# A change to a kernel

A Trainium2 kernel in raw Bass. Each change is traced through the code before it is run; then its result is given, and at the end why.

## The inputs

From the reference program:

~~~python
kernel_name = 'mk_perceiver_d1_seqx_r2_f9faf3'
~~~

The reference program's inputs, by name, type and shape:

~~~text
x: float32 [16, 64, 512]
ctx_1024: float32 [16, 512, 512]
L0_xattn_Wq: float32 [512, 1024]
L0_xattn_bq: float32 [1024]
L0_xattn_Wk: float32 [512, 1024]
L0_xattn_bk: float32 [1024]
L0_xattn_Wv: float32 [512, 1024]
L0_xattn_bv: float32 [1024]
L0_xattn_Wo: float32 [1024, 512]
L0_xattn_bo: float32 [512]
L0_xattn_ln_gamma: float32 [512]
L0_xattn_ln_beta: float32 [512]
L0_attn_Wq: float32 [512, 512]
L0_attn_bq: float32 [512]
L0_attn_Wk: float32 [512, 512]
L0_attn_bk: float32 [512]
L0_attn_Wv: float32 [512, 512]
L0_attn_bv: float32 [512]
L0_attn_Wo: float32 [512, 512]
L0_attn_bo: float32 [512]
L0_ffn_W1: float32 [8, 512, 2048]
L0_ffn_b1: float32 [8, 2048]
L0_ffn_W2: float32 [8, 2048, 512]
L0_ffn_b2: float32 [8, 512]
L0_ffn_Wr: float32 [512, 8]
L0_ffn_br: float32 [8]
~~~

## The kernel

This version passes the check below. Parts that the changes do not touch are left out, as marked.

~~~python
from contextlib import ExitStack
import numpy as np
import concourse.bass as bass
from concourse import mybir
F32 = mybir.dt.float32
F32R = mybir.dt.float32r
BF16 = mybir.dt.bfloat16
U32 = mybir.dt.uint32
I32 = mybir.dt.int32
ALU = mybir.AluOpType
ACT = mybir.ActivationFunctionType
AX = mybir.AxisListType.X
KB = 1024
P = 128
def perceiver_block(nc, a, out):
    B, TB, D = 16, 64, 512
    T = B * TB
    NT = T // P
    KD = D // P
# ... lines 20 to 24 left out
    H2, HD2 = 16, 32
    E, HID = 8, 2048
    NI = HID // P
    EPS = 1e-5
    SCALE1 = HD1 ** -0.5
    SCALE2 = HD2 ** -0.5
    with ExitStack() as stack:
        base = -(-nc.sbuf_base // 64) * 64
        def place(name, kb, shape, dt=F32):
            return nc.alloc_sbuf_tensor_at(name, shape, dt, offset=base + int(kb * KB))
        psum = stack.enter_context(nc.psum_tensor("psum", [P, 8, 512], F32))
        bank = [psum[:, i, :] for i in range(8)]
        small_at = [0]
        def small(name, shape, dt=F32):
            kb = small_at[0]
            n = int(np.prod(shape[1:])) * (2 if dt == BF16 else 4)
            small_at[0] += -(-n // 32) / 32
            assert small_at[0] <= 3
            return place(name, kb, shape, dt)
# ... lines 44 to 50 left out
        rstd = small("rstd", [P, NT])
        nmr = small("nmr", [P, NT])
        bst = small("bst", [P, 4, 6])
        mv2 = small("mv2", [P, 4, 2])
# ... lines 55 to 61 stand in the diff
        maskc = small("maskc", [P, NT, E], BF16)
        c0 = 3
# ... lines 64 to 80 left out
        x1 = place("x1", c0 + 32, [P, NT, D])
# ... lines 82 to 87 left out
        nxall = place("nxall", c0, [P, 2 * KD, T], F32R)
        Wa = [[place(f"Wa{w}{i}", o + 16 + 16 * w + 8 * i, [P, KD, D], F32R) for i in range(2)] for w in range(4)]
        s0 = c0 + 48
        absb = [place(f"absb{w}", s0 + 2 * w, [P, D]) for w in range(4)]
        cosb = place("cosb", s0 + 8, [P, D])
        sinb = place("sinb", s0 + 10, [P, D])
        nx2 = place("nx2", s0 + 12, [P, D])
        wrp = place("wrp", s0 + 14, [P, KD, P])
        r0 = s0 + 16
        x2c = place("x2c", s0 + 20, [P, KD, P])
# ... lines 98 to 111 stand in the diff
        SLOTS = E * T
        table = nc.dram_tensor("route_table", (2 * SLOTS, 2), U32).ap()
        x2n_dram = nc.dram_tensor("x2n_rows", (T + CH * P, D), F32).ap()
        before = place("before", r0, [P, P], BF16)
# ... lines 116 to 138 left out
        def sem(name):
            return stack.enter_context(nc.semaphore(name))
        def split_pairs(lhs, rhs):
            return [p for (lh, ll), (rh, rl) in zip(lhs, rhs) for p in ((lh, rh), (lh, rl), (ll, rh))]
        def pair(x, *idx):
            return (x[0][idx], x[1][idx])
        def wide(v):
            return v.unsqueeze(2).to_broadcast([P, 8, TB])
# ... lines 147 to 150 left out
        w12 = a["W12"]
        L_WQ, L_CTX0, L_WV, L_WK, L_CTX, L_WO, L_WA, L_E = 0, 4, 6, 10, 14, 44, 48, 56
# ... lines 153 to 156 left out
        def w_load(q, i):
            return L_E + q * NI + i
# ... lines 159 to 171 left out
        pT_psum, pT_done, o_psum, o_done = (sem(n) for n in ("pT_psum", "pT_done", "o_psum", "o_done"))
        c_vectors_in = sem("c_vectors_in")
        xr_loaded = [sem(f"xr_loaded{r}") for r in range(2)]
        oT_hi, oT_lo, c_res, c_bias, c_beta = (sem(n) for n in ("oT_hi", "oT_lo", "c_res", "c_bias", "c_beta"))
# ... lines 176 to 189 stand in the diff
        spares_in, e_in, count_psum, count_done = sem("spares_in"), sem("e_in"), sem("count_psum"), sem("count_done")
        listed = [sem(f"listed{e_}") for e_ in range(E)]
        gathered = sem("gathered")
        xgT_psum, xgT_hi, xgT_lo = sem("xgT_psum"), sem("xgT_hi"), sem("xgT_lo")
# ... lines 194 to 202 left out
        def d_on(i, k):
            return 0 <= i - k < NT
        def ahead(i):
            return range(4 * (i - NT), 4 * (i - NT) + 4) if NT <= i < NT + 2 else ()
        def sync_program(sp):
            def fetch(n, src):
                r = raw_of[n]
                dst = raw[r][:] if len(src.shape) == 2 else raw[r][:].rearrange("p (a b) -> p a b", a=src.shape[1])
                if raw_turn[n]:
                    sp.wait_ge(split_done[r], raw_turn[n])
                sp.dma_start(dst, src).then_inc(raw_loaded[r], 16)
# ... lines 214 to 245 left out
            for t in range(NT):
                w, c = divmod(t, 2)
                src = a[("aWq", "aWk", "aWv", "aWo")[w]].rearrange("(k p) n -> p k n", p=P)
                fetch(L_WA + t, src[:, 2 * c:2 * c + 2, :])
                if t == 1:
# ... lines 251 to 254 left out
                    sp.dma_start(brb[:], a["br"].partition_broadcast(P)).then_inc(r_in, 16)
                    sp.wait_ge(router_zero, 1)
                    sp.dma_start(wrp[:, :, 0:E], a["Wr"].rearrange("(k p) e -> p k e", p=P)).then_inc(r_in, 16)
                if t + 1 < NT:
# ... lines 259 to 296 stand in the diff
                if i == 13:
                    sp.wait_ge(out_seeded, SEEDS)
                fetch(w_load(0, i), w12[0, i])
# ... lines 300 to 308 left out
        def store_seed(sp, t):
            sp.wait_ge(acc_done, t + 1)
            sp.dma_start(out[t * P:(t + 1) * P, :], x1[:, t, :]).then_inc(out_seeded, 16)
            if t < CH:
                sp.dma_start(out[T + t * P:T + (t + 1) * P, :], x1[:, t, :]).then_inc(out_seeded, 16)
        SEEDS = 16 * (NT + CH)
        def tensor_program(pe):
            def products(dst, pairs):
                for n, (l, r) in enumerate(pairs):
                    mm = pe.matmul(dst, l, r, start=n == 0, stop=n == len(pairs) - 1)
                return mm
            def transposes(dst, srcs):
                for n, s in enumerate(srcs):
                    mm = pe.transpose(dst[:, n * P:(n + 1) * P], s, ident[:])
                return mm
            def loaded(*loads):
                for n in loads:
                    pe.wait_ge(split_done[raw_of[n]], raw_turn[n] + 1)
# ... lines 327 to 413 left out
            def c_product(t):
# ... lines 415 to 420 left out
                products(bank[r], split_pairs([pair(oT[r], slice(None), j) for j in range(NJ)],
                                              [pair(Wo, slice(None), j) for j in range(NJ)])).then_inc(c_psum, 1)
            def c_normal(t):
                pe.wait_ge(nx_done, t + 1)
# ... lines 425 to 495 stand in the diff
                if t:
                    pe.wait_ge(acc_done, t)
                transposes(bank[7], [nx2[:, k * P:(k + 1) * P] for k in range(KD)]).then_inc(x2T_psum, 1)
            def logits(t):
                if t == 0:
                    pe.wait_ge(r_in, 32)
                pe.wait_ge(x2T_done, t + 1)
                products(bank[7][:, 0:P], [(x2c[:, k, :], wrp[:, k, :]) for k in range(KD)]).then_inc(lg_psum, 1)
            def seed_turn(t):
                pe.wait_ge(route_step, 9 * t + 9)
                pe.wait_ge(slot_step, 7 * t + 1)
                if t == NT - 1:
                    pe.wait_ge(count_done, 2)
                pe.transpose(bank[7][0:E, 0:P], entry_w[:, t, :, 1], ident[:]).then_inc(wT_psum, 1)
            def rank(t):
                if t == 0:
                    pe.wait_ge(e_in, 96)
                pe.wait_ge(route_step, 9 * t + 5)
                pe.wait_ge(seen, t + 1)
                pe.matmul(bank[7][:, 256:256 + E], before[:], maskb[:, t, :], start=True, stop=False)
                pe.matmul(bank[7][:, 256:256 + E], ones[:], maskc[:, t, :], start=False, stop=True).then_inc(rank_psum, 1)
# ... lines 517 to 530 stand in the diff
                    if t:
                        pe.wait_ge(p2T_done, 2 * (t - 1) + w + 1)
                    elif w == 0:
# ... lines 534 to 579 stand in the diff
            mm.then_inc(count_psum, 1)
            seed_turn(NT - 1)
            seed(NT - 1)
# ... lines 583 to 590 left out
            def up(q, i, width):
# ... lines 592 to 595 left out
                if n >= 3:
# ... lines 597 to 603 stand in the diff
                                     [(rows[0][:, k], rows[1][:, k]) for k in range(KD)])).then_inc(h_psum, 1)
            def down(q, i, width):
# ... lines 606 to 608 left out
                if i == 0 and q:
# ... lines 610 to 616 stand in the diff
                                       start=i == 0 and m == 0, stop=i == NI - 1 and m == 2)
                mm.then_inc(y_psum, 1)
# ... lines 619 to 643 left out
        def vector_program(v):
# ... lines 645 to 743 left out
            def shift(ring, pow_done, n, done):
                m, r = mv2[:, ring, :], rstd2[:, ring, :]
                v.wait_ge(pow_done, n + 1)
                v.scalar_tensor_tensor(r[:, 1:2], m[:, 0:1], -1.0, r[:, 0:1], ALU.mult, ALU.mult).then_inc(done, 1)
            def c_scale(t):
# ... lines 749 to 756 left out
                row_stats(x1[:, t, :], 2 + r, x1_stat, t, (x1_done, t + 1))
            def nxT_low(t):
# ... lines 759 to 764 stand in the diff
                    v.wait_ge(d_vectors_in, 96)
# ... lines 766 to 780 stand in the diff
                    oT_low(t + 1)
                if 0 <= t - 2 < NT:
# ... lines 783 to 790 stand in the diff
                    v.wait_ge(c_bias, t + 1)
# ... lines 792 to 814 stand in the diff
                v.wait_ge(lg_psum, t + 1)
                if t:
                    v.wait_ge(route_step, first)
# ... lines 818 to 836 left out
            def take_rank(t):
                v.wait_ge(rank_psum, t + 1)
                if t:
                    v.wait_ge(slot_step, 7 * t)
                v.tensor_copy(rank_i[:], bank[7][:, 256:256 + E]).then_inc(slot_step, 1)
            def list_rows(t):
# ... lines 843 to 856 left out
                v.tensor_tensor(slot[:, t, :], slot_f[:], spare[:, t, :], ALU.add).then_inc(slot_step, 1)
            def take_seed(t):
# ... lines 859 to 916 stand in the diff
            v.tensor_copy(count[:, 0:E], bank[7][:, 272:272 + E]).then_inc(count_done, 1)
            v.tensor_reduce(count[:, E:E + 1], bank[7][:, 272:272 + E], AX, ALU.max).then_inc(count_done, 1)
            list_rows(NT - 1)
            take_seed(NT - 1)
            def rows_low(q, c):
                src = bank[7].rearrange("p (k z) -> p k z", k=KD)
                hi, lo = (x[:, :, c * P:(c + 1) * P] for x in xgT[q % 2])
# ... lines 924 to 928 left out
            def job(q, width, more):
                for i in range(NI + LAG + 1):
                    n = NI * q + i
                    if i < NI:
                        hi, lo = (x[:, 0:width] for x in hs[n % 3])
# ... lines 934 to 966 left out
        def scalar_program(s):
# ... lines 968 to 1093 left out
                    residual(t + 1)
            def slot_left(i):
# ... lines 1096 to 1117 stand in the diff
                    s.wait_ge(lg_psum, NT)
                    s.wait_ge(x2T_psum, NT)
                    s.wait_ge(x2n_stored, 16 * NT)
                    s.wait_ge(rope_done, 2 * NT)
                    s.wait_ge(qkT_psum, 2 * NT)
            def split_ahead(i, part):
# ... lines 1124 to 1202 stand in the diff
                if c == 0 and q >= 2:
                    s.wait_ge(h_psum, NI * (q - 1))
                elif c == 0:
# ... lines 1206 to 1267 left out
        def gpsimd_program(g):
# ... lines 1269 to 1273 left out
            def power(x, done, ready, n):
                g.wait_ge(ready, n)
                g.tensor_tensor(x, x, mhalf[:, 0:x.shape[1]], ALU.pow).then_inc(done, 1)
# ... lines 1277 to 1304 left out
            for t in range(NT + 2):
                if t < NT:
                    w, c = divmod(t, 2)
# ... lines 1308 to 1321 stand in the diff
                    power(rstd2[:, t % 2, 0:1], ya_pow, ya_stat, 3 * t + 3)
            def list_rows(t, experts):
# ... lines 1324 to 1329 left out
            def split_ahead(i, part):
# ... lines 1331 to 1362 stand in the diff
                            table[T * e_:T * (e_ + 1), :].rearrange("(p c) two -> p (c two)", p=P)).then_inc(listed[e_], 16)
# ... lines 1364 to 1405 left out
            with g.If(rows_of[E] > WIDE):
# ... lines 1407 to 1415 stand in the diff
        block.vector(vector_program)
        block.scalar(scalar_program)
        block.gpsimd(gpsimd_program)
def rope_tables():
# ... lines 1420 to 1424 left out
    sin = np.zeros((128, hd), np.float32)
# ... lines 1426 to 1448 left out
def kernel(**inputs):
# ... lines 1450 to 1452 left out
    E, D, HID = g["L0_ffn_W1"].shape
    cols = lambda v: np.ascontiguousarray(v.reshape(-1, 128).T)
    cos, sin = rope_tables()
# ... lines 1456 to 1473 left out
    rows = g["x"].shape[0] * g["x"].shape[1]
# ... lines 1475 to 1478 left out
~~~

## The check

Each version is built for the chip and then run in the instruction-level simulator with its race detector on. The run must end, and the outputs must be finite and agree with the reference within bounds. A version can fail by a data race, a semaphore race, a deadlock, NaN or inf, wrong values, a read of memory that it has not written, or a refusal by the build. The simulator fills memory that was never written with NaN and refuses most reads of bytes that still belong to an earlier tile. The race detector takes semaphore waits and drains, with what follows from them, as order. Queue order serves between TensorE's matmuls and transposes, except in the row-tile case below; on another engine it does not order a compute instruction's write after an earlier compute instruction's read, whatever the distance. It also counts as data races, when nothing orders them, two engines on one PSUM bank and 32-partition quadrant, reads included; two matmuls from different row tiles of one tiling mode into one bank and quadrant; and two Pool instructions in which different Q7 cores both read or both write the same 16 partitions, the cores being counted from each operand's start partition. A wait on an engine's compute instruction covers its earlier compute instructions. Most reads of SBUF or PSUM bytes last written under another tensor's name are refused, padding included.

## Change 1, to the kernel above

~~~diff
--- before.py
+++ after.py
@@ -55,7 +55,7 @@
         rstd2 = small("rstd2", [P, 4, 2])
         mhalf = small("mhalf", [P, 2])
         smn, ssum, srec = (small(n, [P, 3]) for n in ("smn", "ssum", "srec"))
-        mx2, sm2, rc2 = (small(n, [P, 2, 8]) for n in ("mx2", "sm2", "rc2"))
+        mx2, nm2, sm2, rc2 = (small(n, [P, 2, 8]) for n in ("mx2", "nm2", "sm2", "rc2"))
         brb = small("brb", [P, E])
         rt = small("rt", [P, 6, E])
         maskb = small("maskb", [P, NT, E], BF16)
@@ -98,14 +98,11 @@
         qk = [place(f"qk{w}", s0 + 22 + 2 * w, [P, D]) for w in range(2)]
         rtmp = [place(f"rtmp{w}", s0 + 26 + 2 * w, [P, D]) for w in range(2)]
         vn = [place(f"vn{r}", s0 + 30 + 2 * r, [P, D]) for r in range(2)]
-        kT2 = [place(f"kT2{r}", s0 + 34 + 2 * r, [P, KD, P]) for r in range(2)]
+        qT2 = place("qT2", s0 + 34, [P, KD, P])
+        kT2 = place("kT2", s0 + 36, [P, KD, P])
         P2 = [place(f"P2{r}", s0 + 38 + 2 * r, [P, 8, TB]) for r in range(2)]
         PT2 = [place(f"PT2{r}", s0 + 42 + 2 * r, [P, D]) for r in range(2)]
-        s1 = o
-        qbd2 = [place(f"qbd2{r}", s1 + 8 * r, [P, 2, 8, P]) for r in range(2)]
         s2 = o + 80
-        Vbd = [place(f"Vbd{r}", s2 + 4 * r, [P, 2, 4, P]) for r in range(2)]
-        o2f = place("o2f", s2 + 8, [P, 4, P])
         o2 = [place(f"o2{i}", s2 + 10 + 2 * i, [P, 4, P], F32R) for i in range(2)]
         NARROW, MIDDLE, WIDE = 256, 384, 512
         CH = WIDE // P
@@ -176,14 +173,13 @@
         c_psum, c_sum, ya_stat, ya_pow, c_norm = (sem(n) for n in ("c_psum", "c_sum", "ya_stat", "ya_pow", "c_norm"))
         x1_done, x1_stat, x1_pow, x1_shift = (sem(n) for n in ("x1_done", "x1_stat", "x1_pow", "x1_shift"))
         nx_done, nxT_psum, nxT_hi, nxT_lo = (sem(n) for n in ("nx_done", "nxT_psum", "nxT_hi", "nxT_lo"))
-        d_vectors_in, r_in, router_zero, d_zero = (sem(n) for n in ("d_vectors_in", "r_in", "router_zero", "d_zero"))
+        d_vectors_in, r_in, router_zero = (sem(n) for n in ("d_vectors_in", "r_in", "router_zero"))
         qkv_psum, qk_done, rope_sin, rope_cos, rope_done = (sem(n) for n in ("qkv_psum", "qk_done", "rope_sin", "rope_cos", "rope_done"))
         v2_done = sem("v2_done")
-        vbd_loaded = [sem(f"vbd_loaded{r}") for r in range(2)]
-        qkT_psum, qbd2_done, kT2_done = sem("qkT_psum"), sem("qbd2_done"), sem("kT2_done")
-        s2_psum, s2_max, s2_shift, s2_exp, s2_sum, p2_done = (sem(n) for n in ("s2_psum", "s2_max", "s2_shift", "s2_exp", "s2_sum", "p2_done"))
-        p2T_psum, p2T_done, o2_psum, o2_copy, o2_hi, o2_lo = (sem(n) for n in ("p2T_psum", "p2T_done", "o2_psum", "o2_copy", "o2_hi", "o2_lo"))
-        x1_bias, d_psum, x2_done, x2_stat, x2_pow, x2_shift = (sem(n) for n in ("x1_bias", "d_psum", "x2_done", "x2_stat", "x2_pow", "x2_shift"))
+        qkT_psum, qT2_done, kT2_done = sem("qkT_psum"), sem("qT2_done"), sem("kT2_done")
+        s2_psum, s2_max, s2_exp, s2_recip, p2_done = (sem(n) for n in ("s2_psum", "s2_max", "s2_exp", "s2_recip", "p2_done"))
+        p2T_psum, p2T_done, o2_psum, o2_hi, o2_lo = (sem(n) for n in ("p2T_psum", "p2T_done", "o2_psum", "o2_hi", "o2_lo"))
+        x1_bias, d_psum, x2_done, x2_stat, x2_pow = (sem(n) for n in ("x1_bias", "d_psum", "x2_done", "x2_stat", "x2_pow"))
         e_norm, x2n_stored, x2T_psum, x2T_done, lg_psum = (sem(n) for n in ("e_norm", "x2n_stored", "x2T_psum", "x2T_done", "lg_psum"))
         route_step, route_exp, seen, rank_psum, slot_step = (sem(n) for n in ("route_step", "route_exp", "seen", "rank_psum", "slot_step"))
         wT_psum, wT_done, seed_psum, acc_done, out_seeded = (sem(n) for n in ("wT_psum", "wT_done", "seed_psum", "acc_done", "out_seeded"))
@@ -259,38 +255,22 @@
                     residual(t + 1)
             for i in range(3):
                 fetch(w_load(0, i), w12[0, i])
-            for i in range(NT + 3):
+            for i in range(NT + 2):
                 if i == 1:
                     sp.wait_ge(x1_done, NT)
                     sp.wait_ge(c_psum, NT)
                     sp.wait_ge(nxT_psum, NT)
                     for dst, name in ((b2s, "b2"), (before, "before"), (ones, "ones"), (entry, "entry"), (slot_base, "slot_base"), (spare, "spare")):
                         sp.dma_start(dst[:], a[name]).then_inc(e_in, 16)
-                if i == NT + 1:
-                    sp.wait_ge(e_norm, NT)
-                    sp.dma_start(x2n_dram[(NT - 1) * P:NT * P, :], nx2[:]).then_inc(x2n_stored, 16)
+                if d_on(i, 3):
+                    store_seed(sp, i - 3)
                 for n in ahead(i)[0:2]:
                     fetch(w_load(0, n + 3), w12[0, n + 3])
-                if d_on(i, 0):
-                    t, r = i, i % 2
-                    sp.wait_ge(v2_done, t + 1)
-                    sp.wait_ge(d_zero, 4)
-                    if t >= 2:
-                        sp.wait_ge(o2_psum, 2 * (t - 2) + 2)
-                    for b2 in range(2):
-                        for j2 in range(2):
-                            sp.dma_start(Vbd[r][64 * j2:64 * j2 + 64, b2, :, 64 * j2:64 * j2 + 64],
-                                         vn[r][64 * b2:64 * b2 + 64, :].rearrange("p (j z) -> p j z", j=4)[:, :, 64 * j2:64 * j2 + 64]
-                                         ).then_inc(vbd_loaded[r], 16)
-                for n in ahead(i)[2:3]:
-                    fetch(w_load(0, n + 3), w12[0, n + 3])
-                if d_on(i, 3) and i - 3 < NT - 1:
-                    store_seed(sp, i - 3)
-                if d_on(i, 2) and i < NT + 1:
+                if d_on(i, 2):
                     t = i - 2
                     sp.wait_ge(e_norm, t + 1)
                     sp.dma_start(x2n_dram[t * P:(t + 1) * P, :], nx2[:]).then_inc(x2n_stored, 16)
-                for n in ahead(i)[3:4]:
+                for n in ahead(i)[2:4]:
                     fetch(w_load(0, n + 3), w12[0, n + 3])
             store_seed(sp, NT - 1)
             for i in range(11, NI):
@@ -425,71 +405,55 @@
                 if t >= 2:
                     pe.wait_ge(nxT_lo, t - 1)
                 transposes(bank[2 + t % 2], [nxc[:, k * P:(k + 1) * P] for k in range(KD)]).then_inc(nxT_psum, 1)
-            def score_pairs(t, b2):
-                r = t % 2
-                return [(bank[5 + b2][:, j * TB:(j + 1) * TB], qbd2[r][:, b2, j, :], kT2[r][:, j // 2, b2 * TB:(b2 + 1) * TB])
-                        for j in range(8)]
-            def d_products(w, t, ts):
-                big, narrow = [], []
-                if t is not None:
-                    rows = slice(t * P, (t + 1) * P)
-                    big = split_pairs([(nxall[:, k, rows], nxall[:, KD + k, rows]) for k in range(KD)],
-                                      [pair(Wa[w], slice(None), k) for k in range(KD)])
-                    pe.wait_ge(nxT_lo, t + 1)
-                    if t == 0:
-                        loaded(L_WA + 2 * w, L_WA + 2 * w + 1)
-                    if w == 0 and t == 0:
-                        pe.wait_ge(c_sum, NT - 1)
-                    elif w == 0 and t == 1:
-                        pe.wait_ge(qk_done, 1)
-                    elif w == 0:
-                        pe.wait_ge(qk_done, 2 * (t - 1) + 1)
-                        if t >= 3:
-                            pe.wait_ge(x2_done, t - 2)
-                    elif w == 1 and t == 0:
-                        pe.wait_ge(c_sum, NT)
-                    elif w == 1:
-                        pe.wait_ge(qk_done, 2 * (t - 1) + 2)
-                        if t >= 2:
-                            pe.wait_ge(o2_copy, 4 * (t - 1))
-                    elif t == 0:
+            def project(t, w):
+                rows = slice(t * P, (t + 1) * P)
+                pe.wait_ge(nxT_lo, t + 1)
+                if t == 0:
+                    loaded(L_WA + 2 * w, L_WA + 2 * w + 1)
+                    if w < 2:
+                        pe.wait_ge(c_sum, NT - 1 + w)
+                    else:
                         pe.wait_ge(nxT_lo, NT - 1)
-                    else:
-                        pe.wait_ge(v2_done, t)
-                        if t >= 2:
-                            pe.wait_ge(o2_copy, 4 * (t - 1))
-                if ts is not None:
-                    narrow = score_pairs(ts, w)
-                    pe.wait_ge(qbd2_done, 4 * ts + 4)
-                    pe.wait_ge(kT2_done, ts + 1)
-                    if ts:
-                        pe.wait_ge(s2_shift, 2 * (ts - 1) + w + 1)
-                for n in range(max(len(big), len(narrow))):
-                    if n < len(big):
-                        mm = pe.matmul(bank[w], *big[n], start=n == 0, stop=n == len(big) - 1)
-                        if n == len(big) - 1:
-                            mm.then_inc(qkv_psum, 1)
-                    if n < len(narrow):
-                        mm = pe.matmul(*narrow[n], start=True, stop=True)
-                        if n == len(narrow) - 1:
-                            mm.then_inc(s2_psum, 1)
+                elif w == 0:
+                    pe.wait_ge(qk_done, 2 * t - 1)
+                    if t >= 2:
+                        pe.wait_ge(o2_lo, t - 1)
+                elif w == 1:
+                    pe.wait_ge(qk_done, 2 * t)
+                    if t >= 2:
+                        pe.wait_ge(x2_done, t - 1)
+                else:
+                    pe.wait_ge(v2_done, t)
+                products(bank[w], split_pairs([(nxall[:, k, rows], nxall[:, KD + k, rows]) for k in range(KD)],
+                                              [pair(Wa[w], slice(None), k) for k in range(KD)])).then_inc(qkv_psum, 1)
+            def d_scores(t):
+                pe.wait_ge(qT2_done, t + 1)
+                pe.wait_ge(kT2_done, t + 1)
+                for pair_of in range(2):
+                    if t:
+                        pe.wait_ge(s2_exp, 2 * (t - 1) + pair_of + 1)
+                for g in range(4):
+                    for b2 in range(2):
+                        at = (2 * g + b2) * TB
+                        cols = slice(b2 * TB, (b2 + 1) * TB)
+                        for h in (0, 2, 1, 3):
+                            rows = slice(32 * h, 32 * h + 32)
+                            mm = pe.matmul(bank[5 + h // 2][64 * (h % 2):64 * (h % 2) + 64, at:at + TB], qT2[rows, g, cols], kT2[rows, g, cols],
+                                           start=True, stop=True)
+                            if g == 3 and b2 == 1 and h in (1, 3):
+                                mm.then_inc(s2_psum, 1)
             for t in range(NT + 2):
                 if t < NT:
                     c_product(t)
                 else:
-                    d_products(t - NT, 0, None)
+                    project(0, t - NT)
                 if 0 <= t - 2 < NT:
                     c_normal(t - 2)
-            d_products(2, 0, None)
             def d_out(t):
                 pe.wait_ge(o2_lo, t + 1)
                 if t == 0:
                     loaded(L_WA + 6, L_WA + 7)
-                if t + 2 < NT:
-                    pe.wait_ge(qk_done, 2 * (t + 2) + 1)
-                if t:
-                    pe.wait_ge(x2_done, t)
-                products(bank[0], split_pairs([pair(o2, slice(None), g) for g in range(4)],
+                products(bank[1], split_pairs([pair(o2, slice(None), g) for g in range(4)],
                                               [pair(Wa[3], slice(None), g) for g in range(4)])).then_inc(d_psum, 1)
             def turn_x2(t):
                 pe.wait_ge(e_norm, t + 1)
@@ -517,14 +481,14 @@
             def seed(t):
                 pe.wait_ge(wT_done, t + 1)
                 pe.matmul(bank[7], wT[:], b2s[:], start=True, stop=True).then_inc(seed_psum, 1)
-            def turn_p(t, b2):
-                flat = P2[b2][:].rearrange("p j k -> p (j k)")
-                pe.wait_ge(p2_done, 2 * t + b2 + 1)
-                if b2 == 0:
-                    pe.wait_ge(qbd2_done, 4 * t + 4)
+            def turn_p(t, pair_of):
+                flat = P2[pair_of][:].rearrange("p j k -> p (j k)")
+                pe.wait_ge(p2_done, 2 * t + pair_of + 1)
+                if pair_of == 0:
+                    pe.wait_ge(qT2_done, t + 1)
                 else:
                     pe.wait_ge(kT2_done, t + 1)
-                transposes(bank[3 + b2], [flat[:, g * P:(g + 1) * P] for g in range(4)]).then_inc(p2T_psum, 1)
+                transposes(bank[3 + pair_of], [flat[:, g * P:(g + 1) * P] for g in range(4)]).then_inc(p2T_psum, 1)
             def d_turn(t):
                 for w in range(2):
                     pe.wait_ge(rope_done, 2 * t + w + 1)
@@ -534,46 +498,47 @@
                         pe.wait_ge(nxT_lo, NT)
                     transposes(bank[3 + w], [qk[w][:, g * P:(g + 1) * P] for g in range(4)]).then_inc(qkT_psum, 1)
             def d_weigh(t):
-                r = t % 2
-                for b2 in range(2):
-                    pe.wait_ge(p2T_done, 2 * t + b2 + 1)
-                    if b2 == 0:
-                        pe.wait_ge(vbd_loaded[r], 64 * (t // 2 + 1))
-                    if t + 1 < NT:
-                        if b2 == 0:
-                            pe.wait_ge(qk_done, 2 * (t + 1) + 2)
-                        else:
-                            pe.wait_ge(v2_done, t + 2)
-                    elif b2 == 0:
-                        pe.wait_ge(o2_copy, 4 * t)
-                    for g in range(4):
-                        mm = pe.matmul(bank[1 + b2][:, g * P:(g + 1) * P], Vbd[r][:, b2, g, :], PT2[b2][:, g * P:(g + 1) * P], start=True, stop=True)
-                    mm.then_inc(o2_psum, 1)
-            for i in range(NT + 3):
-                t, ts = (i if d_on(i, 0) else None), (i - 1 if d_on(i, 1) else None)
-                if i == NT + 1:
-                    d_out(NT - 1)
-                for w in range(3):
-                    if (d_on(i, 0) and i > 0) or (d_on(i, 1) and w < 2):
-                        d_products(w, t, ts if w < 2 else None)
-                    if d_on(i, 3) and w == 0:
-                        turn_x2(i - 3)
-                    if d_on(i, 3) and w == 1:
-                        logits(i - 3)
-                if d_on(i, 2) and i < NT + 1:
-                    d_out(i - 2)
+                pe.wait_ge(p2T_done, 2 * t + 2)
+                pe.wait_ge(v2_done, t + 1)
+                if t + 1 < NT:
+                    pe.wait_ge(qk_done, 2 * (t + 1) + 2)
+                else:
+                    pe.wait_ge(x2_done, t)
+                for g in range(4):
+                    for h in range(4):
+                        for b2 in range(2):
+                            keys = slice(64 * b2, 64 * b2 + 64)
+                            at = g * P + 64 * (h % 2)
+                            mm = pe.matmul(bank[b2][32 * h:32 * h + 32, g * TB:(g + 1) * TB], vn[t % 2][keys, g * P + 32 * h:g * P + 32 * h + 32],
+                                           PT2[h // 2][keys, at:at + TB], start=True, stop=True)
+                mm.then_inc(o2_psum, 1)
+            for i in range(NT + 2):
+                if 0 < i < NT:
+                    project(i, 0)
+                if d_on(i, 3):
+                    seed(i - 3)
+                if 0 < i < NT:
+                    project(i, 1)
                 if d_on(i, 1):
                     turn_p(i - 1, 0)
                     turn_p(i - 1, 1)
-                if d_on(i, 3) and i - 3 < NT - 1:
-                    rank(i - 3)
-                    seed_turn(i - 3)
+                if d_on(i, 2):
+                    turn_x2(i - 2)
+                if d_on(i, 0):
+                    project(i, 2)
+                if d_on(i, 1):
+                    d_weigh(i - 1)
+                if d_on(i, 2):
+                    logits(i - 2)
                 if d_on(i, 0):
                     d_turn(i)
                 if d_on(i, 1):
-                    d_weigh(i - 1)
-                if d_on(i, 3) and i - 3 < NT - 1:
-                    seed(i - 3)
+                    d_out(i - 1)
+                if d_on(i, 0):
+                    d_scores(i)
+                if d_on(i, 2) and i - 2 < NT - 1:
+                    rank(i - 2)
+                    seed_turn(i - 2)
             rank(NT - 1)
             for n, m in enumerate((maskb, maskc)):
                 mm = pe.matmul(bank[7][:, 272:272 + E], ones[:], m[:, NT - 1, :], start=n == 0, stop=n == 1)
@@ -597,7 +562,7 @@
                     pe.wait_ge(gelu_done, n - 2)
                 elif n == 0:
                     pe.wait_ge(x2_done, NT)
-                    pe.wait_ge(o2_copy, 4 * NT)
+                    pe.wait_ge(o2_lo, NT)
                 rows = [x[:, :, 0:width] for x in xgT[q % 2]]
                 products(bank[n % 3][:, 0:width],
                          split_pairs([(Wh[i][0][:, k * P:(k + 1) * P], Wh[i][1][:, k * P:(k + 1) * P]) for k in range(KD)],
@@ -610,7 +575,7 @@
                     pe.wait_ge(y_done, CH * q)
                 elif i == 0:
                     pe.wait_ge(p2T_done, 2 * NT)
-                    pe.wait_ge(s2_shift, 2 * NT)
+                    pe.wait_ge(s2_exp, 2 * NT)
                 for c in range(width // P):
                     for m, (x, y) in enumerate(((0, 0), (0, 1), (1, 0))):
                         mm = pe.matmul(bank[3 + c], hr[x][:, c * P:(c + 1) * P], Wh[i][y][:, 512:1024],
@@ -759,6 +724,8 @@
                 src, rows = bank[2 + t % 2].rearrange("p (k q) -> p k q", k=KD), slice(t * P, (t + 1) * P)
                 v.wait_ge(nxT_hi, t + 1)
                 v.tensor_tensor(nxall[:, KD:2 * KD, rows], src, nxall[:, 0:KD, rows], ALU.subtract).then_inc(nxT_lo, 1)
+            def turning(x):
+                return x.rearrange("p (h d) -> p h d", d=HD2)[:, :, 10:30]
             def d_bias(t, w):
                 v.wait_ge(qkv_psum, 3 * t + w + 1)
                 if t == 0 and w == 0:
@@ -766,15 +733,19 @@
                 if t:
                     v.wait_ge(qkT_psum, 2 * (t - 1) + w + 1)
                 v.tensor_tensor(qk[w][:], bank[w], absb[w][:], ALU.add).then_inc(qk_done, 1)
-                xe, te, se = (z.rearrange("p (c two) -> p c two", two=2) for z in (qk[w][:], rtmp[w][:], sinb[:]))
-                v.wait_ge(qk_done, 2 * t + w + 1)
+            def d_rope(t, w):
+                q, x, sin = turning(qk[w][:]), turning(rtmp[w][:]), turning(sinb[:])
+                xe, te, se = (z.rearrange("p h (c two) -> p h c two", two=2) for z in (q, x, sin))
+                n = 2 * t + w
+                v.wait_ge(qk_done, n + 1)
                 if t:
-                    v.wait_ge(rope_done, 2 * (t - 1) + w + 1)
-                v.tensor_tensor(te[:, :, 0], xe[:, :, 1], se[:, :, 0], ALU.mult).then_inc(rope_sin, 1)
-                v.tensor_tensor(te[:, :, 1], xe[:, :, 0], se[:, :, 1], ALU.mult).then_inc(rope_sin, 1)
-            def d_rope(t, w):
-                v.wait_ge(rope_cos, 2 * t + w + 1)
-                v.tensor_tensor(qk[w][:], qk[w][:], rtmp[w][:], ALU.add).then_inc(rope_done, 1)
+                    v.wait_ge(rope_done, n - 1)
+                v.tensor_tensor(te[:, :, :, 0], xe[:, :, :, 1], se[:, :, :, 0], ALU.mult).then_inc(rope_sin, 1)
+                v.tensor_tensor(te[:, :, :, 1], xe[:, :, :, 0], se[:, :, :, 1], ALU.mult).then_inc(rope_sin, 1)
+                v.wait_ge(rope_sin, 2 * n + 2)
+                v.tensor_tensor(q, q, turning(cosb[:]), ALU.mult).then_inc(rope_cos, 1)
+                v.wait_ge(rope_cos, n + 1)
+                v.tensor_tensor(q, q, x, ALU.add).then_inc(rope_done, 1)
             oT_low(0)
             for t in range(NT + 2):
                 if t + 1 < NT:
@@ -783,8 +754,6 @@
                     shift(2 + t % 2, x1_pow, t - 2, x1_shift)
                 if 0 <= t - 1 < NT:
                     c_scale(t - 1)
-                if t == NT + 1:
-                    d_bias(0, 0)
                 if 0 <= t - 2 < NT:
                     nxT_low(t - 2)
                 if t < NT:
@@ -792,23 +761,20 @@
                     v.wait_ge(c_psum, t + 1)
                     v.tensor_tensor(ya[t % 2][:], bank[t % 2], ya[t % 2][:], ALU.add).then_inc(c_sum, 1)
                     row_stats(ya[t % 2][:], t % 2, ya_stat, t, (c_sum, t + 1))
-            def softmax_a(t, b2):
-                sv = bank[5 + b2].rearrange("p (j k) -> p j k", j=8)
-                n = 2 * t + b2
+            def d_max(t, pair_of):
+                n = 2 * t + pair_of
                 v.wait_ge(s2_psum, n + 1)
-                v.tensor_reduce(mx2[:, b2, :], sv, AX, ALU.max).then_inc(s2_max, 1)
-                v.wait_ge(s2_max, n + 1)
                 if t:
-                    v.wait_ge(p2T_psum, n - 1)
-                v.tensor_tensor(P2[b2][:], sv, wide(mx2[:, b2, :]), ALU.subtract).then_inc(s2_shift, 1)
-            def softmax_b(t, b2):
-                n = 2 * t + b2
+                    v.wait_ge(s2_exp, n - 1)
+                v.tensor_reduce(mx2[:, pair_of, :], bank[5 + pair_of].rearrange("p (j k) -> p j k", j=8), AX, ALU.max).then_inc(s2_max, 1)
+                v.wait_ge(s2_max, 2 * n + 1)
+                v.tensor_scalar(nm2[:, pair_of, :], mx2[:, pair_of, :], -SCALE2, None, ALU.mult).then_inc(s2_max, 1)
+            def d_share(t, pair_of):
+                n = 2 * t + pair_of
                 v.wait_ge(s2_exp, n + 1)
-                v.tensor_reduce(sm2[:, b2, :], P2[b2][:], AX, ALU.add).then_inc(s2_sum, 1)
-                v.wait_ge(s2_sum, 2 * n + 1)
-                v.reciprocal(rc2[:, b2, :], sm2[:, b2, :]).then_inc(s2_sum, 1)
-                v.wait_ge(s2_sum, 2 * n + 2)
-                v.tensor_tensor(P2[b2][:], P2[b2][:], wide(rc2[:, b2, :]), ALU.mult).then_inc(p2_done, 1)
+                v.reciprocal(rc2[:, pair_of, :], sm2[:, pair_of, :]).then_inc(s2_recip, 1)
+                v.wait_ge(s2_recip, n + 1)
+                v.tensor_tensor(P2[pair_of][:], P2[pair_of][:], wide(rc2[:, pair_of, :]), ALU.mult).then_inc(p2_done, 1)
             def route(t):
                 lg, top, ex, mk, sm, ng = (rt[:, i, :] for i in range(6))
                 first = 9 * t
@@ -859,58 +825,70 @@
                 v.wait_ge(seed_psum, t + 1)
                 v.tensor_tensor(x1[:, t, :], bank[7], x1[:, t, :], ALU.add).then_inc(acc_done, 1)
             def d_out(t):
+                ring = t % 2
                 v.wait_ge(d_psum, t + 1)
                 v.wait_ge(x1_bias, t + 1)
-                v.tensor_tensor(x1[:, t, :], bank[0], x1[:, t, :], ALU.add).then_inc(x2_done, 1)
+                v.tensor_tensor(x1[:, t, :], bank[1], x1[:, t, :], ALU.add).then_inc(x2_done, 1)
                 if t >= 2:
                     v.wait_ge(e_norm, t - 1)
-                row_stats(x1[:, t, :], t % 2, x2_stat, t, (x2_done, t + 1))
+                v.wait_ge(x2_done, t + 1)
+                v.bn_stats(bst[:, ring, :], x1[:, t, :]).then_inc(x2_stat, 1)
+                v.wait_ge(x2_stat, 3 * t + 1)
+                v.bn_aggr(mv2[:, ring, :], bst[:, ring, :]).then_inc(x2_stat, 1)
+                v.wait_ge(x2_stat, 3 * t + 2)
+                v.tensor_scalar(rstd2[:, ring, 0:1], mv2[:, ring, 1:2], EPS, None, ALU.add).then_inc(x2_stat, 1)
+            def norm_x2(t):
+                ring = t % 2
+                v.wait_ge(x2_pow, t + 1)
+                if t:
+                    v.wait_ge(x2T_psum, t)
+                    v.wait_ge(x2n_stored, 16 * t)
+                v.tensor_scalar(nx2[:], x1[:, t, :], mv2[:, ring, 0:1], rstd2[:, ring, 0:1], ALU.subtract, ALU.mult).then_inc(e_norm, 1)
+            def o2_low(t):
+                both = psum[:, 0:2, 0:4 * TB].rearrange("p b (g q) -> p g b q", g=4)
+                hi, lo = (x[:].rearrange("p g (b q) -> p g b q", b=2) for x in o2)
+                v.wait_ge(o2_hi, t + 1)
+                v.tensor_tensor(lo, both, hi, ALU.subtract).then_inc(o2_lo, 1)
             def split_ahead(i, part):
                 for n in ahead(i)[part]:
                     if lo_on_vector(0, n):
                         split_lo(w_load(0, n), Wh[n][1][:], Wh[n][0][:])
-            for i in range(NT + 3):
-                if i == NT + 1:
-                    d_out(NT - 1)
-                    shift((NT - 1) % 2, x2_pow, NT - 1, x2_shift)
-                if d_on(i, 0) and i > 0:
+            for i in range(NT + 2):
+                if d_on(i, 2):
+                    d_out(i - 2)
+                if d_on(i, 1):
+                    d_share(i - 1, 0)
+                if d_on(i, 0):
                     d_bias(i, 0)
                 if d_on(i, 1):
-                    softmax_a(i - 1, 0)
+                    d_share(i - 1, 1)
+                if d_on(i, 2):
+                    norm_x2(i - 2)
                 if d_on(i, 0):
                     d_rope(i, 0)
-                split_ahead(i, slice(0, 1))
-                if d_on(i, 1):
-                    softmax_b(i - 1, 0)
+                if d_on(i, 3):
+                    take_seed(i - 3)
                 if d_on(i, 0):
                     d_bias(i, 1)
-                if d_on(i, 1):
-                    softmax_a(i - 1, 1)
-                if d_on(i, 3):
-                    route(i - 3)
-                if d_on(i, 0):
                     d_rope(i, 1)
-                split_ahead(i, slice(1, 2))
-                if d_on(i, 1):
-                    softmax_b(i - 1, 1)
+                split_ahead(i, slice(0, 1))
                 if d_on(i, 0):
                     v.wait_ge(qkv_psum, 3 * i + 3)
                     if i >= 2:
-                        v.wait_ge(vbd_loaded[i % 2], 64 * (i // 2))
+                        v.wait_ge(o2_psum, i - 1)
                     v.tensor_tensor(vn[i % 2][:], bank[2], absb[2][:], ALU.add).then_inc(v2_done, 1)
-                if d_on(i, 2) and i < NT + 1:
-                    d_out(i - 2)
-                if d_on(i, 3) and i - 3 < NT - 1:
-                    take_rank(i - 3)
+                if d_on(i, 1):
+                    o2_low(i - 1)
+                split_ahead(i, slice(1, 2))
+                if d_on(i, 2):
+                    route(i - 2)
                 split_ahead(i, slice(2, 3))
-                if d_on(i, 1):
-                    v.wait_ge(o2_hi, i)
-                    v.tensor_tensor(o2[1][:], o2f[:], o2[0][:], ALU.subtract).then_inc(o2_lo, 1)
-                if d_on(i, 3) and i - 3 < NT - 1:
-                    list_rows(i - 3)
-                    take_seed(i - 3)
-                if d_on(i, 2) and i < NT + 1:
-                    shift((i - 2) % 2, x2_pow, i - 2, x2_shift)
+                if d_on(i, 0):
+                    d_max(i, 0)
+                    d_max(i, 1)
+                if d_on(i, 2) and i - 2 < NT - 1:
+                    take_rank(i - 2)
+                    list_rows(i - 2)
                 split_ahead(i, slice(3, 4))
             v.wait_ge(count_psum, 1)
             take_rank(NT - 1)
@@ -1096,22 +1074,21 @@
                 if i < 6:
                     s.wait_ge(qkv_psum, 3 * (NT - 1) + i // 2 + 1)
                 elif i < 8:
-                    s.wait_ge(s2_psum, 2 * NT)
+                    s.wait_ge(c_psum, NT)
                 elif i == 8:
                     s.wait_ge(x1_bias, NT)
-                    s.wait_ge(rope_done, 2 * NT)
-                    s.wait_ge(vbd_loaded[1], 64 * (NT // 2))
+                    s.wait_ge(v2_done, NT)
                 elif i == 9:
                     s.wait_ge(rope_done, 2 * NT)
-                    s.wait_ge(vbd_loaded[1], 64 * (NT // 2))
                     s.wait_ge(s2_psum, 2 * NT)
+                    s.wait_ge(o2_psum, NT)
                 elif i == 10:
-                    s.wait_ge(p2T_psum, 2 * NT)
-                    s.wait_ge(o2_psum, 2 * NT)
+                    s.wait_ge(s2_psum, 2 * NT)
+                    s.wait_ge(o2_psum, NT)
                 elif i < 13:
                     s.wait_ge(d_psum, NT)
                 elif i == 15:
-                    s.wait_ge(o2_psum, 2 * NT)
+                    s.wait_ge(o2_psum, NT)
                     s.wait_ge(seed_psum, NT)
                     s.wait_ge(out_seeded, SEEDS)
                 else:
@@ -1124,79 +1101,61 @@
                 for n in ahead(i)[part]:
                     slot_left(n)
                     split_high(w_load(0, n), Wh[n][0][:])
-            def norm_x2(t):
-                ring = t % 2
-                s.wait_ge(x2_shift, t + 1)
+            def d_exp(t, pair_of):
+                n = 2 * t + pair_of
+                s.wait_ge(s2_max, 2 * n + 2)
                 if t:
-                    s.wait_ge(x2T_psum, t)
-                    s.wait_ge(x2n_stored, 16 * t)
-                s.activation(nx2[:], x1[:, t, :], ACT.Identity, bias=rstd2[:, ring, 1:2], scale=rstd2[:, ring, 0:1]).then_inc(e_norm, 1)
-            def turned_p(t, b2):
-                s.wait_ge(p2T_psum, 2 * t + b2 + 1)
+                    s.wait_ge(p2T_psum, n - 1)
+                    s.wait_ge(s2_recip, n - 1)
+                for j in range(8):
+                    act = s.activation(P2[pair_of][:, j, :], bank[5 + pair_of][:, j * TB:(j + 1) * TB], ACT.Exp, bias=nm2[:, pair_of, j:j + 1],
+                                       scale=SCALE2, accum_out=sm2[:, pair_of, j:j + 1])
+                act.then_inc(s2_exp, 1)
+            def turned_p(t, pair_of):
+                s.wait_ge(p2T_psum, 2 * t + pair_of + 1)
                 if t:
-                    s.wait_ge(o2_psum, 2 * (t - 1) + b2 + 1)
-                s.activation(PT2[b2][:], bank[3 + b2], ACT.Copy).then_inc(p2T_done, 1)
+                    s.wait_ge(o2_psum, t)
+                s.activation(PT2[pair_of][:], bank[3 + pair_of], ACT.Copy).then_inc(p2T_done, 1)
             def turned_seed(t):
                 s.wait_ge(wT_psum, t + 1)
                 if t:
                     s.wait_ge(seed_psum, t)
                 s.activation(wT[:], bank[7][0:E, 0:P], ACT.Copy).then_inc(wT_done, 1)
-            for i in range(NT + 3):
+            for i in range(NT + 2):
                 if d_on(i, 3):
-                    t = i - 3
+                    turned_seed(i - 3)
+                if d_on(i, 1):
+                    d_exp(i - 1, 0)
+                    d_exp(i - 1, 1)
+                split_ahead(i, slice(0, 1))
+                if d_on(i, 1):
+                    turned_p(i - 1, 0)
+                    turned_p(i - 1, 1)
+                if d_on(i, 2):
+                    t = i - 2
                     s.wait_ge(x2T_psum, t + 1)
                     if t:
                         s.wait_ge(lg_psum, t)
                     s.activation(x2c[:], bank[7].rearrange("p (k q) -> p k q", k=KD), ACT.Copy).then_inc(x2T_done, 1)
-                if i == NT + 1:
-                    norm_x2(NT - 1)
-                if d_on(i, 1):
-                    s.wait_ge(s2_shift, 2 * (i - 1) + 1)
-                    s.activation(P2[0][:], P2[0][:], ACT.Exp, scale=SCALE2).then_inc(s2_exp, 1)
-                split_ahead(i, slice(0, 1))
-                if d_on(i, 1):
-                    s.wait_ge(s2_shift, 2 * (i - 1) + 2)
-                    s.activation(P2[1][:], P2[1][:], ACT.Exp, scale=SCALE2).then_inc(s2_exp, 1)
-                if d_on(i, 3):
-                    s.wait_ge(route_step, 9 * (i - 3) + 3)
-                    s.activation(rt[:, 2, :], rt[:, 0, :], ACT.Exp, bias=rt[:, 5, 0:1]).then_inc(route_exp, 1)
-                split_ahead(i, slice(1, 2))
-                if d_on(i, 1):
-                    turned_p(i - 1, 0)
-                    turned_p(i - 1, 1)
-                if d_on(i, 3) and i - 3 < NT - 1:
-                    turned_seed(i - 3)
-                if d_on(i, 0):
-                    t, r = i, i % 2
-                    s.wait_ge(qkT_psum, 2 * t + 1)
-                    if t == 0:
-                        s.wait_ge(d_zero, 4)
-                    if t >= 2:
-                        s.wait_ge(s2_psum, 2 * (t - 2) + 2)
-                    src = bank[3].rearrange("p (g b q) -> p b g q", g=4, b=2)
-                    for h in range(4):
-                        rows = slice(32 * h, 32 * h + 32)
-                        dst = qbd2[r][rows, :, h // 2:8:2, 64 * (h % 2):64 * (h % 2) + 64]
-                        s.activation(dst, src[rows], ACT.Copy).then_inc(qbd2_done, 1)
-                    s.wait_ge(qkT_psum, 2 * t + 2)
-                    s.activation(kT2[r][:], bank[4].rearrange("p (g q) -> p g q", g=4), ACT.Copy).then_inc(kT2_done, 1)
-                split_ahead(i, slice(2, 3))
                 if d_on(i, 1):
                     t = i - 1
-                    both = psum[:, 1:3, :].rearrange("p b (g h q) -> p b g h q", g=4, h=2)
-                    s.wait_ge(o2_psum, 2 * t + 2)
-                    if t:
-                        s.wait_ge(o2_lo, t)
-                    for h in range(4):
-                        rows = slice(32 * h, 32 * h + 32)
-                        s.activation(o2f[rows, :, :].rearrange("p g (b q) -> p b g q", b=2), both[rows, :, :, h % 2, :], ACT.Copy).then_inc(o2_copy, 1)
-                    s.wait_ge(o2_copy, 4 * t + 4)
+                    s.wait_ge(o2_psum, t + 1)
                     if t:
                         s.wait_ge(d_psum, t)
-                    s.activation(o2[0][:], o2f[:], ACT.Copy).then_inc(o2_hi, 1)
-                if d_on(i, 2) and i < NT + 1:
-                    norm_x2(i - 2)
-                split_ahead(i, slice(3, 4))
+                    s.activation(o2[0][:].rearrange("p g (b q) -> p g b q", b=2), psum[:, 0:2, 0:4 * TB].rearrange("p b (g q) -> p g b q", g=4),
+                                 ACT.Copy).then_inc(o2_hi, 1)
+                split_ahead(i, slice(1, 2))
+                if d_on(i, 0):
+                    s.wait_ge(qkT_psum, 2 * i + 1)
+                    if i:
+                        s.wait_ge(s2_psum, 2 * i)
+                    s.activation(qT2[:], bank[3].rearrange("p (g q) -> p g q", g=4), ACT.Copy).then_inc(qT2_done, 1)
+                    s.wait_ge(qkT_psum, 2 * i + 2)
+                    s.activation(kT2[:], bank[4].rearrange("p (g q) -> p g q", g=4), ACT.Copy).then_inc(kT2_done, 1)
+                if d_on(i, 2):
+                    s.wait_ge(route_step, 9 * (i - 2) + 3)
+                    s.activation(rt[:, 2, :], rt[:, 0, :], ACT.Exp, bias=rt[:, 5, 0:1]).then_inc(route_exp, 1)
+                split_ahead(i, slice(2, 4))
             tab_w = tab[:].bitcast(F32)
             def rows_high(q, c):
                 src = bank[7].rearrange("p (k z) -> p k z", k=KD)
@@ -1308,14 +1267,8 @@
                     split_lo(L_WA + t, Wa[w][1][:, 2 * c:2 * c + 2, :], Wa[w][0][:, 2 * c:2 * c + 2, :])
                 if t == 1:
                     g.memset(wrp[:], 0.0).then_inc(router_zero, 1)
-                if t == NT:
-                    g.wait_ge(c_psum, NT)
-                    for x in qbd2:
-                        g.memset(x[:], 0.0).then_inc(d_zero, 1)
                 if 0 <= t - 1 < NT:
                     power(rstd2[:, 2 + (t - 1) % 2, 0:1], x1_pow, x1_stat, 3 * (t - 1) + 3)
-                if t == NT + 1:
-                    rope(g, 0, 0)
                 if t + 1 < NT:
                     residual(t + 1)
                 if t < NT:
@@ -1331,32 +1284,20 @@
                 for n in ahead(i)[part]:
                     if not lo_on_vector(0, n):
                         split_lo(w_load(0, n), Wh[n][1][:], Wh[n][0][:])
-            for i in range(NT + 3):
-                if i == NT + 1:
-                    power(rstd2[:, (NT - 1) % 2, 0:1], x2_pow, x2_stat, 3 * NT)
-                if d_on(i, 0) and i > 0:
-                    rope(g, i, 0)
-                if d_on(i, 4):
-                    list_rows(i - 4, range(0, 3))
-                split_ahead(i, slice(0, 1))
-                if d_on(i, 0):
-                    rope(g, i, 1)
-                if i == 0:
+            for i in range(NT + 2):
+                if i == 1:
                     g.wait_ge(x1_done, NT)
-                    for x in Vbd:
-                        g.memset(x[:], 0.0).then_inc(d_zero, 1)
-                if i == 1:
                     g.memset(maskc[:, 0, :], 0.0).then_inc(seen, 1)
-                split_ahead(i, slice(1, 2))
+                if d_on(i, 2):
+                    power(rstd2[:, (i - 2) % 2, 0:1], x2_pow, x2_stat, 3 * (i - 2) + 3)
+                if d_on(i, 3):
+                    list_rows(i - 3, range(0, E))
                 if d_on(i, 0):
                     if i == 0:
                         g.wait_ge(nxT_lo, NT)
+                        g.wait_ge(d_vectors_in, 96)
                     g.tensor_tensor(x1[:, i, :], x1[:, i, :], absb[3][:], ALU.add).then_inc(x1_bias, 1)
-                if d_on(i, 2) and i < NT + 1:
-                    power(rstd2[:, (i - 2) % 2, 0:1], x2_pow, x2_stat, 3 * (i - 2) + 3)
-                if d_on(i, 4):
-                    list_rows(i - 4, range(3, E))
-                split_ahead(i, slice(2, 4))
+                split_ahead(i, slice(0, 4))
             def get_list(e_):
                 g.wait_ge(listed[e_], LISTED)
                 g.dma_start(tab[:, e_, :, :].rearrange("p c two -> p (c two)"),
@@ -1407,9 +1348,6 @@
                 gather(E)
                 for q in range(E, 2 * E):
                     job(q, WIDE, q + 1 < 2 * E)
-        def rope(g, t, w):
-            g.wait_ge(rope_sin, 4 * t + 2 * w + 2)
-            g.tensor_tensor(qk[w][:], qk[w][:], cosb[:], ALU.mult).then_inc(rope_cos, 1)
         block = stack.enter_context(nc.Block())
         block.sync(sync_program)
         block.tensor(tensor_program)
~~~

### Trace

1. The hunks in order.
 - `nm2` joins the small area, 64 bytes.
 - Placement drops `qbd2`, `Vbd` and `o2f`. `kT2` becomes one buffer at s0+36, and `qT2` takes s0+34.
 - Semaphores `d_zero`, `vbd_loaded`, `qbd2_done`, `s2_shift`, `s2_sum`, `o2_copy`, `x2_shift` go; `qT2_done`, `s2_recip` arrive.
 - Sync: the V DMAs go, and stores move one trip earlier.
 - Tensor: `project`, `d_scores` (banks 5, 6, row tiles of 32), `d_weigh` (banks 0, 1, row tiles of 64), `d_out` into bank 1, new loop order.
 - `up` and `down` waits are renamed.
 - Vector: rope on 20 of 32 columns, `d_max`, `d_share`, `norm_x2`, `o2_low`.
 - Scalar: `slot_left`, `d_exp` with `accum_out`, `qT2`/`kT2` copies, `o2[0]` straight from PSUM.
 - Pool: memsets and rope go; list and bias move.

2. Does `d_scores` put two row tiles in one bank and quadrant? The output is `bank[5 + h // 2][64 * (h % 2):...]` from rows 32h. Head 0 (rows 0-31) goes to bank 5, partitions 0-63. Head 1 (rows 32-63) goes to bank 5, 64-127. Heads 2 and 3 split bank 6 alike. Every bank and quadrant sees one row tile. The Trainium skill's tensor page allows tile starts 0/32/64/96, so rows 96 are legal.

3. Same question for `d_weigh`: keys 64*b2 go to `bank[b2]`, so row tile 0 owns bank 0 and row tile 64 owns bank 1. The column tile is 32h. All matmuls are single products with `start=True`, so cleared written-bits cost nothing.

4. Values. A score sits at partition 64(h%2)+q, column (2g+b2)*64+k. Transposed per g, its partition is 64*b2+k and its column g*128+64(h%2)+q. `d_weigh` reads `PT2[h // 2][keys, at:at + TB]` with `at = g*P + 64*(h%2)`, which matches. The output lands at partition 32h+d, bank b2, column g*64+q. The copy `"p b (g q) -> p g b q"` into `o2` viewed as g, b, q is right, and every element of columns 0-255 is written before it.

5. The softmax: `nm2 = -SCALE2 * max`, then Exp(SCALE2*x + nm2), with one row sum per j in `accum_out`. Eight disjoint columns, the increment on the eighth, whose wait covers the earlier seven. The formula agrees with the old one.

6. Is `s2_psum` early? Order h = 0, 2, 1, 3; increments come on h=1 and h=3 at the last g, b2. At 2t+1 bank 5 is complete while PE may still write head 3 into bank 6. `d_max(t, 0)` reads bank 5 only. Pair 1 waits 2t+2. No collision.

7. Reuse of softmax buffers, n = 2t+pair. `mx2`/`nm2`: `v.wait_ge(s2_exp, n - 1)`, for t=1 pair 0 s2_exp >= 1, which is exp of n=0, itself after `s2_max` 2. `P2`: `p2T_psum, n - 1`. `sm2`: `s2_recip, n - 1`. `rc2` has no own wait; s2_exp n+1 implies p2T_psum n-1, which implies p2_done n-1, the earlier reader. Ordered.

8. Banks 0 to 2, NT=8. project(0,0) waits c_sum 7 (tile 6, bank 0), project(0,1) c_sum 8, project(0,2) nxT_lo 7 (tile 6, bank 2). project(4,0) waits qk_done 7 and o2_lo 3: tile 2 has been read from bank 0. project(4,1) waits qk_done 8 and x2_done 3: d_out(2) has been read from bank 1. d_weigh(3) waits qk_done 10. The last, d_weigh(7), waits `x2_done, 7`, with bank 0 covered by d_out(6)'s earlier o2_lo 7. d_out(t) overwrites bank 1 after o2_lo t+1, itself after o2_hi.

9. Banks 3 to 6: turn_p waits `qT2_done`/`kT2_done`; d_turn waits p2T_done of the tile before; scores wait both s2_exp counts. `qT2` is rewritten after `s2_psum, 2 * i`, when both readers are finished. `vn[i%2]` waits o2_psum i-1. `o2[0]` waits d_psum t, and `o2[1]` inherits that through o2_hi.

10. Rope. Is dropping columns 0-9 and 30-31 right? That needs cos 1 and sin 0 there. The table rows are left out; a three-axis split of 32 dims gives 10 each, remainder 2, and a first axis of length one would have angle zero. The zero-initialised `sin` is compatible with that, but printed lines do not settle it. Order: sin products wait qk_done n+1 and rope_done n-1, cos waits `rope_sin, 2 * n + 2`, add waits rope_cos n+1. Unwritten `rtmp` columns are never read, since `x` is the same slice.

11. Deadlock, middle trip i=5. PE project(5,0) needs qk_done 9 and o2_lo 4, both from trip 4. seed(2) needs scalar turned_seed(2), first in its trip. project(5,1) needs x2_done 4, first on vector. turn_p(4) needs d_share(4), fed by d_exp(4), whose s2_max came in trip 4. turn_x2(3) needs norm_x2(3) and acc_done 3; take_seed(2) needs seed(2), already issued. d_weigh(4) needs qk_done 12 and v2_done 5. d_turn(5) needs rope only. d_out(4) needs o2_low(4), ahead of route. d_scores(5) feeds d_max(5), then rank(3) after route(3), whose exp follows kT2(5). No cycle.

12. Ends: trips 8 and 9. turned_seed, seed and Pool's list_rows reach tile 6 at i=9; route reaches 7; rank(7) onward follow the loop. The scalar's final turned seed is in left-out lines, as earlier. Sync's fetch(3), fetch(4) at i=8 need splits 0 and 1, done in trip 8 without the pending x2n store(6). At i=9 norm_x2(7) needs store(6), issued in trip 8. Closed.

13. `norm_x2` on vector: `x2_pow, t + 1` covers `mv2` and `rstd2`; `x2T_psum, t` and `x2n_stored, 16 * t` cover `nx2`. The ring is reused in d_out(t) after e_norm t-1. Pointer scalars are both fp32.

14. `slot_left`: slots 6, 7 need only c_psum, as `qbd2` is gone; slot 8 needs the absb readers, v2_done and x1_bias; slots 9, 10 wait s2_psum and o2_psum NT, the latter implying p2T_psum. `up` waits o2_lo NT and x2_done for banks 0, 1; `down` waits s2_exp 2*NT for 5, 6. Any left-out wait on o2_psum is not visible.

15. Operands: `both` in `o2_low` is partition plus three free dims with one PSUM input, within the three-pattern layout. The small area's total cannot be formed; growth is 64 bytes against an assert of 3 KB.

16. No fault was found in printed lines. The riskiest new access is the row-tiled writes to banks 5 and 6, closed by the `h // 2` bank with the `h % 2` half. What remains is the partial rope on unseen tables. Forecast: it passes.

Verdict before the run: it passes the check (chance of passing: 80 in 100).

### Result

The version passed the check. It also gave the right result on a Trainium2 chip.

## Why change 1 passed

A near version failed with a data race:

~~~text
PsumBankConflict: PSUM bank conflict (core 0): DVE READ(psum) and the earlier PE WRITE(psum) both use PSUM bank 7, partitions 0-31, and nothing orders them: the earlier instruction is PE instruction #6045 and engine DVE is only synchronized with PE instructions through #6044.
Prior Instruction I-8417 :  PE Matmult wait:S[wT_done]>=7 out=[dt.float32@psum_set+3584:[[4096, 128], [1, 512]]] in=[dt.float32@b2s_166_set:[[512, 8], [1, 512]], dt.float32@wT_51_set:[[128, 8], [1, 128]]] start_tensor_calc=True stop_tensor_calc=True tile_size=(32, 128) tile_position=(0, 0)  update:S[seed_psum]++1
[cut]
~~~

From that version to this one:

~~~diff
--- before.py
+++ after.py
@@ -273,5 +273,4 @@
                 for n in ahead(i)[2:4]:
                     fetch(w_load(0, n + 3), w12[0, n + 3])
-            store_seed(sp, NT - 2)
             store_seed(sp, NT - 1)
             for i in range(11, NI):
@@ -541,5 +540,4 @@
                     rank(i - 2)
                     seed_turn(i - 2)
-            seed(NT - 2)
             rank(NT - 1)
             for n, m in enumerate((maskb, maskc)):
@@ -893,5 +891,4 @@
                     list_rows(i - 2)
                 split_ahead(i, slice(3, 4))
-            take_seed(NT - 2)
             v.wait_ge(count_psum, 1)
             take_rank(NT - 1)
@@ -1160,5 +1157,4 @@
                     s.activation(rt[:, 2, :], rt[:, 0, :], ACT.Exp, bias=rt[:, 5, 0:1]).then_inc(route_exp, 1)
                 split_ahead(i, slice(2, 4))
-            turned_seed(NT - 2)
             tab_w = tab[:].bitcast(F32)
             def rows_high(q, c):
@@ -1303,5 +1299,4 @@
                     g.tensor_tensor(x1[:, i, :], x1[:, i, :], absb[3][:], ALU.add).then_inc(x1_bias, 1)
                 split_ahead(i, slice(0, 4))
-            list_rows(NT - 2, range(0, E))
             def get_list(e_):
                 g.wait_ge(listed[e_], LISTED)
~~~

The easiest break is the loop's tail. NT is 8 and the loop has NT + 2 trips, so trip 9 still meets `if d_on(i, 3): seed(i - 3)` and issues seed(6). The vector's in-loop `take_seed(i - 3)` consumes it, and `turn_x2(7)` waits `acc_done` 7 before bank 7 is overwritten. After `logits(7)` the next bank-7 write is `rank(NT - 1)`, which waits `route_step` 9·7+5 = 68.

The near version issues `seed(NT - 2)` a second time after the loop. Its only wait, `wT_done` >= 7, is met by the first turn of tile 6, as the message's wait shows. The matmul therefore follows `logits(7)` with nothing holding it. By the printed order the logits matmul is likely #6044 and the repeated seed #6045.

`route(7)` learns of PE through `lg_psum` 8, and the extra `take_seed(NT - 2)` waits a `seed_psum` of 7 that the first seed already met. One of them, likely route's read, is the unnamed DVE READ.

The deciding rule is the check's: two engines must not use one PSUM bank and quadrant when nothing orders them. The message applies it to bank 7, partitions 0-31. The near version on a chip: not run.

The trace in hindsight. Step 12 decided it: "reach tile 6 at i=9" is what makes a second call for tile 6 superfluous, and step 11 checked the `acc_done` wait that protects bank 7 in a middle trip. Step 16 ranked the row-tiled writes as riskiest; steps 2 and 3 close those correctly.

Step 1 is false in "stores move one trip earlier": `store_seed(i - 3)` and the x2n store for i - 2 stay in the same trips and only change place inside them. Step 11's "d_turn(5) needs rope only" omits the `p2T_done` wait (9, then 10) that step 9 names; it adds nothing, because d_weigh(4) has already waited for 10 in the same queue.

Step 10 rested on left-out rope tables and a guess about axis split; the pass settles that the shortened rope gives the right values for this input. Step 12's claim on fetches and splits rested on the left-out raw ring, and its final turned seed on left-out lines; the run ended without a hang.

To carry over. When a pipelined loop's trip count or stage delay changes, list which tile each stage reaches in the last trip and match it against the calls after the loop: a repeated stage finds its counting waits already met, and one that writes a shared PSUM bank can do so unordered.
